# A change to a kernel

A Trainium2 kernel in raw Bass. Each change is traced through the code before it is run; then its result is given, and at the end why.

## The inputs

From the reference program:

~~~python
kernel_name = 'mk_decoder_preln_d2_seqx_r8_c7dfa6'
~~~

The reference program's inputs, by name, type and shape:

~~~text
x: float32 [32, 64, 128]
ctx_1024: float32 [32, 64, 128]
L0_attn_w_qkv: float32 [384, 128]
L0_attn_b_qkv: float32 [384]
L0_attn_ln_gamma: float32 [128]
L0_attn_ln_beta: float32 [128]
L0_xattn_w_q: float32 [128, 128]
L0_xattn_b_q: float32 [128]
L0_xattn_w_k: float32 [32, 128]
L0_xattn_b_k: float32 [32]
L0_xattn_w_v: float32 [32, 128]
L0_xattn_b_v: float32 [32]
L0_xattn_w_o: float32 [128, 128]
L0_xattn_b_o: float32 [128]
L0_ffn_gate_w: float32 [8, 128]
L0_ffn_lb_bias: float32 [8]
L0_ffn_expert_gate_w: float32 [8, 64, 128]
L0_ffn_expert_up_w: float32 [8, 64, 128]
L0_ffn_expert_down_w: float32 [8, 128, 64]
L0_ffn_shared_gate_w: float32 [128, 128]
L0_ffn_shared_up_w: float32 [128, 128]
L0_ffn_shared_down_w: float32 [128, 128]
L1_attn_Wkqv: float32 [16, 128, 264]
L1_attn_bkqv: float32 [16, 264]
L1_attn_Wp: float32 [128, 128]
L1_attn_bp: float32 [128]
L1_xattn_Wq: float32 [128, 128]
L1_xattn_bq: float32 [128]
L1_xattn_Wk: float32 [128, 128]
L1_xattn_bk: float32 [128]
L1_xattn_Wv: float32 [128, 128]
L1_xattn_bv: float32 [128]
L1_xattn_Wo: float32 [128, 128]
L1_xattn_bo: float32 [128]
L1_xattn_w1: float32 [64, 3]
L1_xattn_b1: float32 [64]
L1_xattn_w2: float32 [64, 64]
L1_xattn_b2: float32 [64]
L1_xattn_w3: float32 [1, 64]
L1_xattn_b3: float32 [1]
L1_ffn_w1: float32 [512, 128]
L1_ffn_conv_w: float32 [512, 1, 3]
L1_ffn_conv_b: float32 [512]
L1_ffn_w2: float32 [128, 512]
~~~

## The kernel

This version passes the check below. Parts that the changes do not touch are left out, as marked.

~~~python
from collections import namedtuple
from contextlib import ExitStack
import numpy as np
import concourse.bass as bass
from concourse import mybir
F32 = mybir.dt.float32
BF16 = mybir.dt.bfloat16
I32 = mybir.dt.int32
ALU = mybir.AluOpType
ACT = mybir.ActivationFunctionType
AX = mybir.AxisListType
B, S, D = 32, 64, 128
# ... lines 13 to 15 left out
PAIRS = TILES // 2
TOK = 2 * P
PB = TOK // S
G = 4
# ... lines 20 to 59 left out
def build(nc, x_in, ctx_in, packs_in, out):
    at, width = offsets()
    with ExitStack() as ctx:
        def sb(name, shape, dt=F32):
            return ctx.enter_context(nc.sbuf_tensor(name, shape, dt))
# ... lines 65 to 94 left out
        vareps = sb("vareps", [P, 2, 1])
        rstd = sb("rstd", [P, 2, 1])
        minus_half = sb("minus_half", [P, 2, 1])
        xT = sb("xT", [P, TOK])
        cT = sb("cT", [P, TOK])
        vT = sb("vT", [P, TOK])
        qT = sb("qT", [P, TOK])
        keybias = sb("keybias", [P, HG])
        querybias = sb("querybias", [P, G])
        qx = sb("qx", [P, G, TOK])
        kx = sb("kx", [P, HG, TOK])
        vbd = sb("vbd", [P, PB, H // 2, 2, VW])
        rowmax = sb("rowmax", [P, G, 2, HG])
        shifted = sb("shifted", [P, G, UNIT])
        probs = sb("probs", [P, G, UNIT])
        probsT = sb("probsT", [P, 2, 4, P])
        rsum = sb("rsum", [P, 2, H])
        heads = sb("heads", [P, 2, D])
        headsT = sb("headsT", [P, TOK])
        zeros = sb("zeros", [P, 2, D])
        isnan = sb("isnan", [P, 2, D], I32)
        qh = sb("qh", [P, 3, TOK])
        biasprod = sb("biasprod", [P, H])
        biasmaps = sb("biasmaps", [P, 2, H])
        rowq, colq = biasmaps[:, 0, :], biasmaps[:, 1, :]
        rowterm = sb("rowterm", [P, 2, H])
        cmask = sb("cmask", [P, 2, UNIT])
        big = sb("big", [P, TILES * H * S])
        kept = big[:].rearrange("p (t c) -> p t c", t=TILES)
        maps = big[:, FC * B * S:FC * B * S + H * D]
        hidden = big[:, 0:FC * B * S].rearrange("p (k n) -> p k n", k=FC)
        ksum = sb("ksum", [P, PB])
        bk64 = sb("bk64", [P, 1])
        ksb = sb("ksb", [P, PB, H])
        squares = sb("squares", [P, G, UNIT])
        esums = sb("esums", [P, 2, 2, H])
        feat = sb("feat", [P, 3, 2, H])
        recipz = sb("recipz", [P, 2, H])
        feats = sb("feats", [3, PB * H])
        hid1 = sb("hid1", [P, PB * H])
        hid2 = sb("hid2", [P, PB * H])
        logt = sb("logt", [P, 2, H])
        over_t = sb("over_t", [P, 2, H])
        half_over_t = sb("half_over_t", [P, 2, H])
        tempered = wt["D"][:, 0:G * UNIT].rearrange("p (g c) -> p g c", g=G)
        silu = shifted[:].rearrange("p g (t n) -> p (g t) n", n=TOK)
        logits = sb("logits", [P, TILES, E8])
        key = sb("key", [P, TILES, E8])
        eq = sb("eq", [P, TILES, E8])
        hot1 = sb("hot1", [P, TILES, E8])
        hot2 = sb("hot2", [P, TILES, E8])
        score = sb("score", [P, TILES, E8])
        sel = sb("sel", [P, TILES, E8])
        tok1 = sb("tok1", [P, TILES])
        tally = sb("tally", [P, 2 * E8])
        total = sb("total", [P, 2 * E8])
        selp = sb("selp", [P, 2, E8])
        selT = sb("selT", [E8, TOK], BF16)
        selmat = sb("selmat", [E8, 4 * P], BF16)
        hm = [sb("hm", [P, FC, TOK]),
              probs[:].rearrange("p g (t n) -> p (g t) n", n=TOK)]
        wsum = sb("wsum", [P, 2])
        wmean = sb("wmean", [P, 2])
        wscale = sb("wscale", [P, 2])
        taps = big[:, 0:3 * HID].rearrange("p (k f) -> p k f", k=3)
        w2q = sb("w2q", [P, HC * D], BF16)
        identb = sb("identb", [P, P], BF16)
        amax = sb("amax", [P, 2])
        ainv = sb("ainv", [P, 2])
        xi = sb("xi", [P, 2, D])
        xs = qx[:, 0:3, :]
        hs = shifted[:, 2:4, :]
        hr = probs[:, 0:2, :]
        hi8 = squares[:, 0, :].bitcast(BF16).rearrange("p (t f) -> p t f", t=2)
        hT = squares[:, 1, :].bitcast(BF16).rearrange("p (t f) -> p t f", t=2)
        hmax = sb("hmax", [P, 2])
        hinv = sb("hinv", [P, 2])
        outstep = sb("outstep", [P, 2])
        psS = [ctx.enter_context(nc.psum_tensor(f"psS{i}", [P, 512], F32)) for i in range(2)]
        psT = [ctx.enter_context(nc.psum_tensor(f"psT{i}", [P, 512], F32)) for i in range(2)]
        psO = ctx.enter_context(nc.psum_tensor("psO", [P, 512], F32))
        psV = ctx.enter_context(nc.psum_tensor("psV", [P, 512], F32))
        tokensT = [xT, headsT]
        scorebank = [psS[0], psS[1], None]
        psK = ctx.enter_context(nc.psum_tensor("psK", [P, 512], F32))
        psQ = ctx.enter_context(nc.psum_tensor("psQ", [P, 512], F32))
        scorebank[2] = psQ
        hiddenbank = [psS[0], psS[1], psQ, psT[0], psT[1]]
        maskbank = [psS[0], psS[1], psT[0], psT[1]]
        downbank = [psV, psQ]
        psTb = [t[:, :].bitcast(BF16) for t in psT]
        O = psO[:, 0:2 * H * VW].rearrange("p (a h v) -> p a h v", a=2, h=H)
        load = sems("load", "first x A B C D E F out")
        loads = {"A": load.A, "B": load.B, "C": load.C, "D": load.D, "E": load.E, "F": load.F}
        init = sems("init", "pool round")
        ident = w("ident")
        def pair(t, j):
            return t[:, bass.ds(2 * j, 2), :]
        def tile_of(t, j):
            if isinstance(j, int):
                return lambda a: t[:, 2 * j + a, :]
            return lambda a: t[:, bass.ds(2 * j + a, 1), :].rearrange("p o d -> p (o d)")
        def norm_stats(dve, n, j, src, freed, count):
            for a in range(2):
                nc.vector.bn_stats(stats[:, a, :], src(a)).then_inc(n.stats.sem, 1)
            dve.wait_ge(n.stats.sem, n.stats.at(2 * j + 2))
            nc.vector.memset(carrier[:], 0.0)
            for a in range(2):
                nc.vector.bn_aggr(mv[:, a, :], stats[:, a, :]).then_inc(n.aggr.sem, 1)
            dve.wait_ge(n.aggr.sem, n.aggr.at(2 * j + 2))
            dve.wait_ge(freed.sem, freed.at(count))
            nc.vector.tensor_scalar(vareps[:], mv[:, :, 1:2], EPS, None, ALU.add).then_inc(n.vareps.sem, 1)
        def norm_rstd(pool, n, j, freed, count):
            pool.wait_ge(n.vareps.sem, n.vareps.at(j + 1))
            pool.wait_ge(freed.sem, freed.at(count))
            nc.gpsimd.tensor_tensor(rstd[:], vareps[:], minus_half[:], ALU.pow).then_inc(n.rstd.sem, 1)
        def norm_apply(dve, n, j, src, dst, freed, count):
            dve.wait_ge(n.rstd.sem, n.rstd.at(j + 1))
            dve.wait_ge(freed.sem, freed.at(count))
            for a in range(2):
                nc.vector.tensor_scalar(dst[:, a, :], src(a), mv[:, a, 0:1], rstd[:, a, :],
                                        ALU.subtract, ALU.mult).then_inc(n.normed.sem, 1)
        def norm_signals(prefix=""):
            return signals("stats:2 aggr:2 vareps:1 rstd:1 normed:2 xT_ps:1", prefix)
        def attention(st, wst=None, affine=False, cross=False, wide=False, out_proj=True, scale=DH ** -0.5,
                      queries=True, values=True, guard=False):
            n = norm_signals() if queries else None
            n0 = norm_signals("first_") if affine else None
            own = signals(f"shift:{G} exp:{G}", "" if queries else "tempered_")
            s = signals(("xT:1 rowmax:4 " + ("q_ps:16 q:16 scores:16 row_ps:1 row:1 cmask:4 " if wide else
                                                 "k_ps:1 q:4 k:4 scores:4 ")) * queries
                          + f"v_ps:1 v:2 tr:{G} pT:{G} pv:{G} recip:1 heads:1 res:1 " * values
                          + "headsT_ps:1 headsT:1 out_ps:1 " * out_proj + "ctx:16 " * cross + "vctx:16 " * (cross and values)
                          + f"masked:{G} " * wide + "nans:2 " * guard)
            s = named(dict(s._asdict(), shift=own.shift, exp=own.exp))
            projected = (s.scores, H) if wide else (s.k_ps if cross and queries else s.v_ps, 1)
            return named(dict(st=st, w=wst or st, affine=affine, cross=cross, wide=wide, out_proj=out_proj, scale=scale,
                              queries=queries, values=values, guard=guard, n=n, n0=n0, s=s, projected=projected,
                              p=probs if queries else tempered, tbank=(lambda g: g % 2) if queries and not wide else (lambda g: 0)))
        def pe_tokens_transposed(pe, a, j):
            n, s = a.n, a.s
            pe.wait_ge(n.normed.sem, n.normed.at(2 * j + 2))
            if a.wide:
                pe.wait_ge(s.q.sem, s.q.at(H * j))
            else:
                pe.wait_ge(s.k.sem, s.k.at(HG * j))
            if a is E1:
                pe.wait_ge(e.ksum.sem, e.ksum.at(j))
            for t in range(2):
                last = nc.tensor.transpose(psK[:, t * P:(t + 1) * P], xn[:, t, :], ident)
            last.then_inc(n.xT_ps.sem, 1)
        def pe_queries(pe, a, j):
            s = a.s
            pe.wait_ge(s.xT.sem, s.xT.at(j + 1))
            if a.wide:
                pe.wait_ge(s.pT.sem, s.pT.at(G * (j - 1)))
                pe.wait_ge(s.row.sem, s.row.at(j))
                for t in range(2):
                    o = psT[0][:, t * H:(t + 1) * H]
                    nc.tensor.matmul(o, xT[:, t * P:(t + 1) * P], rowq, start=True, stop=False)
                    last = nc.tensor.matmul(o, ones[:], biasprod[:], start=False, stop=True)
                last.then_inc(s.row_ps.sem, 1)
                return
            nc.tensor.matmul(psK[:, 0:TOK], w(a.w + "_wq"), xT[:], start=True, stop=True)
            if a.cross:
                pe.wait_ge(s.ctx.sem, s.ctx.at(16 * j + 16))
            nc.tensor.matmul(psK[:, TOK:2 * TOK], w(a.w + "_wk"), (cT if a.cross else xT)[:], start=True,
                             stop=True).then_inc(s.k_ps.sem, 1)
        def pe_front(pe, a, j):
            pe_tokens_transposed(pe, a, j)
# ... lines 265 to 314 left out
        def pe_scores(pe, a, j, units):
# ... lines 316 to 319 left out
            for g in units:
                for b in range(PB):
                    o = 64 * (b % 2)
                    last = nc.tensor.matmul(scorebank[g % 3][o:o + 64, (b // 2) * 256:(b // 2) * 256 + 256],
# ... lines 324 to 326 left out
        def dve_rowmax(dve, a, j, g):
# ... lines 328 to 331 left out
            nc.vector.tensor_reduce(rowmax[:, g, :, :].rearrange("p t h -> p (t h)"),
                                    scorebank[g % 3][:, :].rearrange("p (r m) -> p r m", m=S), AX.X, ALU.max).then_inc(s.rowmax.sem, 1)
        def dve_shift(dve, a, j, g):
# ... lines 335 to 339 left out
            nc.vector.tensor_tensor(shifted[:, g, :].rearrange("p (r m) -> p r m", m=S),
                                    scorebank[g % 3][:, :].rearrange("p (r m) -> p r m", m=S),
# ... lines 342 to 431 left out
        slots = [psK[:, 0:TOK], psQ[:, 0:TOK], psT[1][:, 0:TOK]]
# ... lines 433 to 461 left out
        def pe_wide_scores(pe, a, j, g):
            s = a.s
            for h in range(HG * g, HG * g + HG):
# ... lines 465 to 469 left out
                for b in range(PB):
                    o, c = 64 * (b % 2), (b // 2) * 256 + (h % HG) * S
                    last = nc.tensor.matmul(psS[g % 2][o:o + 64, c:c + S], qh[:, h % 3, b * S:(b + 1) * S],
# ... lines 473 to 493 left out
        def dve_wide_softmax(dve, a, j, g):
# ... lines 495 to 500 left out
            nc.vector.tensor_tensor(shifted[:, g, :], psS[g % 2][:, :], cmask[:, g % 2, :], ALU.add).then_inc(s.masked.sem, 1)
# ... lines 502 to 790 left out
        def pe_conv(pe, j, t):
            pe.wait_ge(f.xs.sem, f.xs.at(3 * j + 3))
            pe.wait_ge(f.silu.sem, f.silu.at(2 * j + t - 1))
            for k in range(3):
                nc.tensor.matmul(psS[t][:, :], xs[:, k, t * P:(t + 1) * P], taps[:, k, :], start=(k == 0), stop=False)
            nc.tensor.matmul(psS[t][:, :], ones[0:1, 0:P], w("F_cb")[0:1, :], start=False, stop=True).then_inc(f.h_ps.sem, 1)
        def act_silu(act, j, t):
            act.wait_ge(f.h_ps.sem, f.h_ps.at(2 * j + t + 1))
            act.wait_ge(f.hr.sem, f.hr.at(2 * j + t - 1))
            nc.scalar.activation(hs[:, t, :], psS[t][:, :], ACT.Silu).then_inc(f.silu.sem, 1)
# ... lines 801 to 918 left out
        def next_act(act, a):
            p = NEXT[a.st]
            act.wait_ge(loads[p].sem, loads[p].at(16))
            if p == "C":
                act_hidden_tokens(act, 0, 0)
                return
            following = {"B": Bx, "E": E1}[p]
            act_tokens(act, following, 0)
            act_queries(act, following, 0)
            if p == "E":
                act_plain_queries(act, following, 0)
            act_keys(act, following, 0)
        def attention_pe(pe, a):
            def step(i, before=True, tokens=True, scores=True):
                before = before and a.out_proj
                if scores:
                    pe_scores(pe, a, i + 1, (0,))
                if before:
                    pe_headsT(pe, a, i - 1)
                if scores:
                    pe_scores(pe, a, i + 1, (1,))
                pe_transpose(pe, a, i, 0)
                if before:
                    pe_out(pe, a, i - 1)
                if scores:
                    pe_scores(pe, a, i + 1, (2,))
                pe_transpose(pe, a, i, 1)
                if scores:
                    pe_value_projection(pe, a, i + 1)
                if tokens:
                    pe_tokens_transposed(pe, a, i + 2)
                if is_step(i, PAIRS - 1):
                    next_pe(pe, a)
                pe_values(pe, a, i, 0)
                if scores:
                    pe_scores(pe, a, i + 1, (3,))
                if tokens:
                    pe_queries(pe, a, i + 2)
                pe_transpose(pe, a, i, 2)
                pe_values(pe, a, i, 1)
                pe_transpose(pe, a, i, 3)
                pe_values(pe, a, i, 2)
                pe_values(pe, a, i, 3)
            def wide_step(i, before=True, tokens=True, scores=True):
                if scores:
                    pe_project(pe, a, i + 1, 0)
                    pe_project(pe, a, i + 1, 1)
                pe.wait_ge(a.s.row.sem, a.s.row.at(i + 2 if scores else PAIRS))
                for g in range(G):
                    pe_transpose(pe, a, i, g)
                    if before and g == 1:
                        pe_out(pe, a, i - 1)
                    if scores:
                        pe_wide_scores(pe, a, i + 1, g)
                    if before and g == 0:
                        pe_headsT(pe, a, i - 1)
                    if scores and g == 2:
                        pe_value_projection(pe, a, i + 1)
                    if tokens and g == 3:
                        pe_tokens_transposed(pe, a, i + 2)
                    if is_step(i, PAIRS - 1) and g == 1:
                        next_pe(pe, a)
                    pe_values(pe, a, i, g)
                if tokens:
                    pe_queries(pe, a, i + 2)
            if a.wide:
                bias_maps_pe(pe, 1)
                pe.wait_ge(d.biasprod.sem, d.biasprod.at(1))
            if a.st not in NEXT.values():
                pe_front(pe, a, 0)
            if a.wide:
                pe_project(pe, a, 0, 0)
                pe_project(pe, a, 0, 1)
                for g in range(G):
                    pe_wide_scores(pe, a, 0, g)
                    if g == 0:
                        weights_pe(pe)
            else:
                pe_scores(pe, a, 0, (0, 1, 2))
                pe_scores(pe, a, 0, (3,))
            pe_value_projection(pe, a, 0)
            pe_front(pe, a, 1)
            over_bodies(pe, wide_step if a.wide else step)
            if a.out_proj:
                pe_headsT(pe, a, PAIRS - 1, more=False)
                pe_out(pe, a, PAIRS - 1)
        def attention_act(act, a):
            def front(i):
                act_tokens(act, a, i)
                if a.wide:
                    act_rowterm(act, a, i)
                else:
                    act_queries(act, a, i)
                    act_keys(act, a, i)
            def step(i, before=True, tokens=True, scores=True):
                if before and a.out_proj:
                    act_headsT(act, a, i - 1)
                act_probsT(act, a, i, 0)
                act_probsT(act, a, i, 1)
                if is_step(i, PAIRS - 1):
                    next_act(act, a)
                if tokens:
                    act_tokens(act, a, i + 2)
                if scores:
                    act_exp(act, a, i + 1, 0)
                if tokens:
                    act_queries(act, a, i + 2, (0, 1))
                act_probsT(act, a, i, 2)
                act_probsT(act, a, i, 3)
                if tokens:
                    act_keys(act, a, i + 2)
                    act_queries(act, a, i + 2, (2, 3))
                if scores:
                    act_exp(act, a, i + 1, 1)
                    act_exp(act, a, i + 1, 2)
                    act_exp(act, a, i + 1, 3)
            def wide_step(i, before=True, tokens=True, scores=True):
                for g in range(G):
                    if scores:
                        act_wide_queries(act, a, i + 1, range(HG * g, HG * g + 2))
                    act_probsT(act, a, i, g)
                    if before and g == 1:
                        act_headsT(act, a, i - 1)
                    if is_step(i, PAIRS - 1) and g == 1:
                        next_act(act, a)
                    if scores:
                        act_wide_queries(act, a, i + 1, range(HG * g + 2, HG * g + 3))
                        if g:
                            act_exp(act, a, i + 1, g - 1)
                        act_wide_queries(act, a, i + 1, range(HG * g + 3, HG * g + HG))
                if tokens:
                    front(i + 2)
                if scores:
                    act_exp(act, a, i + 1, 3)
            if a.wide:
                bias_maps_act(act)
                act.wait_ge(d.inplace.sem, d.inplace.at(6))
            if a.st not in NEXT.values():
                front(0)
            if a.wide:
                act_wide_queries(act, a, 0, range(0, H))
            for g in range(G):
                if g == 3:
                    front(1)
                act_exp(act, a, 0, g)
            over_bodies(act, wide_step if a.wide else step)
            if a.out_proj:
                act_headsT(act, a, PAIRS - 1)
        def bias_copies(dve, a):
            nc.vector.tensor_scalar(querybias[:], w("groupmask"), w(a.w + "_bq"), None, ALU.mult).then_inc(kb[a.st].sem, 1)
            nc.vector.tensor_scalar(keybias[:], w("headmask"), w(a.w + "_bk"), None, ALU.mult).then_inc(kb[a.st].sem, 1)
        def attention_dve(dve, a):
            def softmax(i, after_first, after_second, residual):
                if a.wide:
                    dve_wide_softmax(dve, a, i, 0)
                    after_first()
                    dve_wide_softmax(dve, a, i, 1)
                    after_second()
                    dve_wide_softmax(dve, a, i, 2)
                    dve_wide_softmax(dve, a, i, 3)
                else:
                    dve_rowmax(dve, a, i, 0)
                    dve_rowmax(dve, a, i, 1)
                    dve_shift(dve, a, i, 0)
                    residual()
                    after_first()
                    dve_rowmax(dve, a, i, 2)
                    dve_shift(dve, a, i, 1)
                    dve_rowmax(dve, a, i, 3)
                    dve_shift(dve, a, i, 2)
                    after_second()
                    dve_shift(dve, a, i, 3)
            def step(i, before=True, tokens=True, scores=True):
                def residual(j):
                    if before and a.out_proj:
                        dve_residual(dve, a, j)
                def after_first():
                    if tokens and a.affine:
                        dve_norm_plain(dve, a, i + 3)
                    elif tokens and a.wide:
                        dve_norm_apply(dve, a, i + 2)
                def after_second():
                    if tokens and not a.wide:
                        dve_norm_apply(dve, a, i + 3)
                    if a.wide:
                        residual(i - 1)
                if tokens:
                    dve_norm_stats(dve, a, i + (2 if a.wide else 3))
                if scores:
                    softmax(i + 1, after_first, after_second, lambda: residual(i - 1))
                if before and not scores:
                    residual(i - 1)
                if is_step(i, PAIRS - 1):
                    next_dve(dve, a)
                dve_reciprocal(dve, a, i)
                if scores:
                    dve_values(dve, a, i + 1)
                dve_heads(dve, a, i)
                if not a.out_proj:
                    dve_residual(dve, a, i)
            if a.wide:
                nc.vector.tensor_tensor(biasprod[:], w("D_bq"), w("D_bk"), ALU.mult).then_inc(d.biasprod.sem, 1)
            if a is A:
                bias_copies(dve, a)
            if a.st not in NEXT.values():
                dve_norm(dve, a, 0)
            if a is A:
# ... lines 1126 to 1157 left out
        def is_step(i, n):
            return isinstance(i, int) and i == n
# ... lines 1160 to 1166 left out
        def tempered_pe(pe):
            def step(i):
                first, mlp, second, output = within(i, 0, PAIRS), within(i, 1, PAIRS + 1), within(i, 2, PAIRS + 2), within(i, 3, PAIRS + 3)
                tokens = within(i, 0, PAIRS - 1)
                if is_step(i, PAIRS + 1):
                    pe_tokens(pe, 0)
                if is_step(i, PAIRS + 2):
# ... lines 1174 to 1186 left out
                if is_step(i, PAIRS + 2):
# ... lines 1188 to 1219 left out
        def tempered_act(act):
            def step(i):
# ... lines 1222 to 1233 left out
                if is_step(i, PAIRS + 1):
# ... lines 1235 to 1266 left out
        def tempered_dve(dve):
            def step(i):
# ... lines 1269 to 1309 left out
                if is_step(i, PAIRS):
                    taps_dve(dve)
                    dve_quantised_norm(dve, 0)
                if is_step(i, PAIRS + 1):
# ... lines 1314 to 1477 left out
        mapbank = [psS[0], psS[1], psT[0], psT[1]]
# ... lines 1479 to 1656 left out
~~~

## The check

Each version is built for the chip and then run in the instruction-level simulator with its race detector on. The run must end, and the outputs must be finite and agree with the reference within bounds. A version can fail by a data race, a semaphore race, a deadlock, NaN or inf, wrong values, a read of memory that it has not written, or a refusal by the build. The simulator fills memory that was never written with NaN and refuses most reads of bytes that still belong to an earlier tile.

## Change 1, to the kernel above

~~~diff
--- before.py
+++ after.py
@@ -1015,8 +1015,6 @@
                     act_headsT(act, a, i - 1)
                 act_probsT(act, a, i, 0)
                 act_probsT(act, a, i, 1)
-                if is_step(i, PAIRS - 1):
-                    next_act(act, a)
                 if tokens:
                     act_tokens(act, a, i + 2)
                 if scores:
@@ -1025,6 +1023,8 @@
                     act_queries(act, a, i + 2, (0, 1))
                 act_probsT(act, a, i, 2)
                 act_probsT(act, a, i, 3)
+                if is_step(i, PAIRS - 1):
+                    next_act(act, a)
                 if tokens:
                     act_keys(act, a, i + 2)
                     act_queries(act, a, i + 2, (2, 3))
@@ -1039,7 +1039,7 @@
                     act_probsT(act, a, i, g)
                     if before and g == 1:
                         act_headsT(act, a, i - 1)
-                    if is_step(i, PAIRS - 1) and g == 1:
+                    if is_step(i, PAIRS - 1) and g == G - 1:
                         next_act(act, a)
                     if scores:
                         act_wide_queries(act, a, i + 1, range(HG * g + 2, HG * g + 3))
~~~

### Trace

1. The hunks, in order.
 - Hunk 1 removes `if is_step(i, PAIRS - 1): next_act(act, a)` from its place after `act_probsT(act, a, i, 1)` in the narrow ACT `step`.
 - Hunk 2 puts the same call after `act_probsT(act, a, i, 3)`. It touches the ACT queue order, the next stage's `xT`, `qx`, `kx` copies out of `psK`, and the semaphores `tr`, `pT`, `xT`, `q`, `k`.
 - Hunk 3 moves the call in `wide_step` from `g == 1` to `g == G - 1`, which is g = 3 since `G = 4`. It touches the same kinds of semaphores, for the stage after D.
 - No buffer, shape or operand changes.

2. What `next_act` issues. It waits on `loads[p].sem`. For p == "C" it issues `act_hidden_tokens(act, 0, 0)`. For "B" and "E" it issues `act_tokens(act, following, 0)`, `act_queries(act, following, 0)` and `act_keys(act, following, 0)`, with `following` being `Bx` or `E1`. These are the only ACT front for pair 0 of `Bx`, because `attention_act` runs `front(0)` only `if a.st not in NEXT.values()`.

3. The mirror on PE. `attention_pe` runs `pe_front(pe, a, 0)` only `if a.st not in NEXT.values()`, and then goes to `pe_scores(pe, a, 0, (0, 1, 2))` and later `pe_front(pe, a, 1)`. So the pair 0 front of Bx has to come from `next_pe`, and likely that of E1 too. The body of `next_pe` is left out. A front begins with `pe_tokens_transposed`, and its projections are `pe_queries`, whose first printed wait is `pe.wait_ge(s.xT.sem, s.xT.at(j + 1))`. With j = 0 that needs one increment of the following stage's `xT`, declared `xT:1` per pair. The copy of transposed tokens out of `psK` is `act_tokens`, so the increment has to come from `next_act`.

4. Ordinary trips, i below `PAIRS - 1`. For i = 0 or a middle i the moved `if` is false in both places, so the ACT order is as before: `act_probsT` 0, 1, `act_tokens(i + 2)`, then `act_probsT` 2, 3. On PE, `pe_queries(i + 2)` stands before `pe_transpose(pe, a, i, 2)`, and the `act_tokens` it needs stands before `act_probsT(i, 2)`. These trips are untouched.

5. Last trip of the narrow step, i = PAIRS - 1, where `tokens` and `scores` should be off. PE order: `pe_transpose` 0, `pe_transpose` 1, `next_pe`, `pe_values` 0, `pe_transpose` 2, `pe_values` 1, `pe_transpose` 3. New ACT order: `act_probsT` 0, 1, 2, 3, then `next_act`. Can ACT pass `act_probsT(.., 2)` before `next_pe` ends? It moves the transposed probabilities of unit 2 into `probsT`, which needs `tr` (declared `tr:{G}`) to reach 4i + 3. Its wait line is left out, yet the data exist only after `pe_transpose(pe, a, i, 2)`, which PE issues after `next_pe`.

6. The circle, taken at A to Bx. PE stands in `next_pe` at the `xT` wait for value 1. The increment is in `act_tokens(act, Bx, 0)`, behind `act_probsT(A, i, 2)` on ACT. That one awaits the third transpose of the last pair, behind `next_pe` on PE. The Trainium skill's PSUM page states that ScalarE's queue is strict FIFO and that MATMULs start and complete in program order, so neither queue can jump its blocked wait. Both stop for ever. Before the change `next_act` stood ahead of `act_probsT` 2, which broke this circle.

7. The wide step at D to E1. PE calls `next_pe` at g == 1, after `pe_transpose(.., 1)` and before `pe_transpose(.., 2)`. ACT now calls `next_act` at g == 3, after `act_probsT(.., 2)` and `(.., 3)`. E1's `pe_queries` awaits `xT` from `next_act`, and `act_probsT` 2 awaits PE's transpose 2. The same circle closes a second time.

8. Could another hazard be met earlier? The move only delays ACT copies within one queue, and their readers wait on semaphores; no new access or operand appears. For p == "C" the hidden-token path has its PE half left out, so no claim is made there; it is not needed for the finding.

9. Weighing. The block at the end of the first chained attention holds on every schedule, since it rests on two in-order queues and a wait cycle. The one unseen piece is `next_pe`'s exact body, which the missing pair 0 front all but fixes. The forecast is a deadlock between PE and ACT.

Verdict before the run: it deadlocks (chance of passing: 4 in 100).

### Result

The version deadlocked.

~~~text
DeadlockException: Deadlock detected!
simulate(): machine quiescent with 19 timeline(s) still parked — deadlock:
  Core 0: PE waits for ACT, ACT waits for PE.
  The program has branches, so an instruction said to be still to come may never run.
  Core 0: PE is stuck at I-5238 (Matmult, kernel.py:258): xT (Sem125) is 8 and must be >= 9. ACT I-600 (Activation, kernel.py:285) would add 1, but comes 3 instructions after I-594, where ACT is stuck; 13 more instructions would add to it.
  Core 0: ACT is stuck at I-594 (Activation, kernel.py:366): tr (Sem133) is 30 and must be >
~~~

## Trying a fix

Step 6 found this: PE holds at `xT` 8, needing 9, while ACT holds at `tr` 30, its bound cut off. The repair keeps the later `next_act` and puts `next_pe` behind the last transpose; step 7's wide circle needs the same move.

~~~diff
--- before.py
+++ after.py
@@ -948,6 +948,4 @@
                 if tokens:
                     pe_tokens_transposed(pe, a, i + 2)
-                if is_step(i, PAIRS - 1):
-                    next_pe(pe, a)
                 pe_values(pe, a, i, 0)
                 if scores:
@@ -958,4 +956,6 @@
                 pe_values(pe, a, i, 1)
                 pe_transpose(pe, a, i, 3)
+                if is_step(i, PAIRS - 1):
+                    next_pe(pe, a)
                 pe_values(pe, a, i, 2)
                 pe_values(pe, a, i, 3)
@@ -977,5 +977,5 @@
                     if tokens and g == 3:
                         pe_tokens_transposed(pe, a, i + 2)
-                    if is_step(i, PAIRS - 1) and g == 1:
+                    if is_step(i, PAIRS - 1) and g == G - 1:
                         next_pe(pe, a)
                     pe_values(pe, a, i, g)
~~~

All four transposes, and the values of units 0 and 1 that likely free both `probsT` slots, now precede `next_pe`. ACT can therefore finish its four copies and reach `next_act` in both steps. The counts and buffers stay the same. The risk is in the left-out bodies: `next_pe` may have a wait fitted to its old place, or `next_dve` may depend on it. Its inputs from DVE are still issued before the reciprocal, so a pass is likely. Chance of passing: 86 in 100.

The patched version passed the check.

The run confirms that both engines pass the narrow and wide handovers with `next_act` kept late; the patched version was not run on a chip. The patch cures the wait cycle. It gives up starting `next_pe` ahead of the last two transposes and ahead of the values of units 0 and 1 or, in the wide step, 1 and 2. Neither stage's move was tested alone. The forecast guessed at the left-out `next_dve` and at what frees `probsT`. Step 6 found the circle only; the counts 8, 9 and 30 that the try credits to it are the message's.

## Why change 1 failed

The rule is that an in-order queue must not stand, ahead of an increment, at a wait for work that another in-order queue issues only after its own wait for that increment. It comes from the code and from the Trainium skill's PSUM page, which makes ScalarE's queue strict FIFO and keeps MATMULs in program order. Before the change, `next_pe` stood between transposes 1 and 2, and `next_act` between `act_probsT` 1 and 2, so neither call stood behind work that needed the other. A chip would hang too (not run).

The trace in hindsight. The decisive steps that hold are 5 and 6, apart from one value. Step 6 is false in "the `xT` wait for value 1": the message requires 9 with 8 reached, so the count likely carries on from the stage before. Step 5's "4i + 3" gives 31 for i = 7, one above the 30 shown.

The result makes it likely that `next_pe` holds the wait on `xT` that `next_act` meets; the message does not name the call. Step 9 is false in "The one unseen piece": step 5 itself says that the `tr` wait line is left out.

Step 2's list for "E" omits `act_plain_queries(act, following, 0)`. Step 7's second circle was not reached in the failing run. In the patched version both wide calls stand at `g == G - 1`, so it is absent there. That the wide stage leads to E1, and A to Bx, was inferred, since `NEXT` is not printed; the message names no stage.

To carry over. When a call that feeds another engine is moved later in one queue, list the waits it now stands behind, and check that none needs work the other engine issues after its wait on that call.
